# A change to a kernel

A Trainium2 kernel in raw Bass. Each change is traced through the code before it is run; then its result is given, and at the end why.

## The inputs

From the reference program:

~~~python
kernel_name = 'mk_perceiver_d1_seqx_r4_2f5d79'
~~~

The reference program's inputs, by name, type and shape:

~~~text
x: float32 [4, 256, 256]
ctx_1024: float32 [4, 4096, 256]
mask_BxSxS2_fk0: float32 [4, 256, 4096]
L0_xattn_weights: float32 [256, 256]
L0_xattn_bias: float32 [256]
L0_attn_Wq: float32 [256, 256]
L0_attn_Wk: float32 [256, 256]
L0_attn_Wv: float32 [256, 256]
L0_attn_Wout: float32 [256, 256]
L0_attn_bout: float32 [256]
L0_ffn_Wr: float32 [256, 64]
L0_ffn_br: float32 [64]
L0_ffn_Wup: float32 [64, 256, 64]
L0_ffn_bup: float32 [64, 64]
L0_ffn_Wgate: float32 [64, 256, 64]
L0_ffn_bgate: float32 [64, 64]
L0_ffn_Wdown: float32 [64, 64, 256]
L0_ffn_bdown: float32 [64, 256]
~~~

## The kernel

This version passes the check below. Parts that the changes do not touch are left out, as marked.

~~~python
from contextlib import ExitStack
import concourse.bass as bass
from concourse import mybir
F32 = mybir.dt.float32
F32R = mybir.dt.float32r
ALU = mybir.AluOpType
ACT = mybir.ActivationFunctionType
AX = mybir.AxisListType
P = 128
BANK = 512
EPS = 1e-5
def wait(eng, sem, n):
    if isinstance(n, int) and n <= 0:
        return
    eng.wait_ge(sem, n)
def ln_transpose(nc, X, XNT, ident, tag, split=None):
    NT, D = X.shape[1], X.shape[2]
    DC = D // P
    with ExitStack() as ctx:
        def sb(name, shape, dt=F32):
            return ctx.enter_context(nc.sbuf_tensor(f"{tag}_{name}", shape, dt))
        def sem(name):
            return ctx.enter_context(nc.semaphore(f"{tag}_{name}"))
        stats = sb("stats", [P, NT, 6])
        mv = sb("mv", [P, NT, 2])
        vare = sb("vare", [P, NT])
        std = sb("std", [P, NT])
        rstd = sb("rstd", [P, NT])
        newt = sb("newt", [P, NT])
        XN = sb("XN", [P, NT, D])
        psT = [[ctx.enter_context(nc.psum_tensor(f"{tag}_psT{k}_{c}", [P, 2 * P], F32)) for c in range(DC)]
               for k in range(NT // 2)]
        stats_done = sem("stats_done")
        mv_done = sem("mv_done")
        vare_done = sem("vare_done")
        std_done = sem("std_done")
        newton = sem("newton")
        xn_done = sem("xn_done")
# ... lines 39 to 94 left out
    NT, D = X.shape[1], X.shape[2]
    DC = D // P
    with ExitStack() as ctx:
        def sb(name, shape, dt=F32):
            return ctx.enter_context(nc.sbuf_tensor(f"{tag}_{name}", shape, dt))
        def sem(name):
            return ctx.enter_context(nc.semaphore(f"{tag}_{name}"))
        w_raw = sb("w_raw", [P, DC, D])
        w_hi = sb("w_hi", [P, DC, D], F32R)
        w_lo = sb("w_lo", [P, DC, D], F32R)
        at_hi = sb("at_hi", [P, 2, DC, P], F32R)
        at_lo = sb("at_lo", [P, 2, DC, P], F32R)
        bias = sb("bias", [P, D])
        psT = [ctx.enter_context(nc.psum_tensor(f"{tag}_psT{k}", [P, DC, P], F32)) for k in range(2)]
        psO = [ctx.enter_context(nc.psum_tensor(f"{tag}_psO{k}", [P, BANK], F32)) for k in range(2)]
        w_in = sem("w_in")
        bias_in = sem("bias_in")
        whi_done = sem("whi_done")
        wlo_done = sem("wlo_done")
# ... lines 114 to 118 left out
        added = sem("added")
# ... lines 120 to 176 left out
def cross_attention(nc, XNT, ctxT_dram, ctx_dram, mask_dram, bias_dram, ident, O):
    TEMP = 0.72
    B, D, SK = ctxT_dram.shape
    DC = D // P
# ... lines 181 to 183 left out
    NQ = mask_dram.shape[1] // P
# ... lines 185 to 187 left out
    with ExitStack() as ctx:
        def sb(name, shape, dt=F32):
            return ctx.enter_context(nc.sbuf_tensor(f"xa_{name}", shape, dt))
        def ps(name, shape):
            return ctx.enter_context(nc.psum_tensor(f"xa_{name}", shape, F32))
        def sem(name):
            return ctx.enter_context(nc.semaphore(f"xa_{name}"))
# ... lines 195 to 200 left out
        S = sb("S", [P, NJ, NQ, KB])
        probs = sb("probs", [P, 2, NQ, KB])
# ... lines 203 to 206 left out
        bias = sb("bias", [P, D])
# ... lines 208 to 212 left out
        rinv = sb("rinv", [P, NQ])
        olo = sb("olo", [P, NQ, D])
        psS = [ps(f"psS{q}", [P, KB]) for q in range(NQ)]
        psP = [ps(f"psP{q}", [P, KC, P]) for q in range(NQ)]
        psO = [ps(f"psO{q}", [P, 2 * D]) for q in range(NQ)]
# ... lines 218 to 220 left out
        bias_in = sem("bias_in")
        khi_done = sem("khi_done")
        klo_done = sem("klo_done")
        vhi_done = sem("vhi_done")
        vlo_done = sem("vlo_done")
# ... lines 226 to 231 left out
        exp_done = sem("exp_done")
        masked = sem("masked")
        pT_done = sem("pT_done")
        phi_done = sem("phi_done")
        plo_done = sem("plo_done")
        pv_done = sem("pv_done")
        rowsum_done = sem("rowsum_done")
        rinv_done = sem("rinv_done")
# ... lines 240 to 257 left out
            def turn(i, scoring, weighing):
                for j in range(NJ):
                    if scoring:
                        wait(sp, khi_done, blocks(i, j - 2))
                        wait(sp, klo_done, blocks(i, j - 2))
                        sp.dma_start(keysT_raw[:, j % 2], ctxT_v[i, :, :, j * KB:(j + 1) * KB]).then_inc(keysT_in[j % 2], 16)
                    if weighing:
                        wait(sp, vhi_done, blocks(i - 1, j - 2))
                        wait(sp, vlo_done, blocks(i - 1, j - 2))
                        sp.dma_start(vals_raw[:, j % 2], ctx_v[i - 1, j]).then_inc(vals_in[j % 2], 16)
                        wait(sp, masked, tiles(i - 1, j - 2, NQ - 1))
                        sp.dma_start(mask[:, j % 2], mask_v[i - 1, :, :, j * KB:(j + 1) * KB]).then_inc(mask_in[j % 2], 16)
# ... lines 270 to 315 left out
        def _(dve):
# ... lines 317 to 363 left out
            def turn(i, scoring, weighing):
# ... lines 365 to 386 left out
        def _(pool):
            def apply_mask(b, j):
                pool.wait_ge(mask_in[j % 2], slot_loads(b, j))
                for q in range(NQ):
                    pool.wait_ge(exp_done, tiles(b, j, q))
                    nc.gpsimd.tensor_tensor(probs[:, j % 2, q, :], probs[:, j % 2, q, :], mask[:, j % 2, q, :],
                                            ALU.mult).then_inc(masked, 1)
            def split_values(b, j):
                pool.wait_ge(vhi_done, blocks(b, j))
                nc.gpsimd.tensor_tensor(vals[:, j % 2, :, 1, :], vals_raw[:, j % 2],
                                        vals[:, j % 2, :, 0, :].bitcast(F32), ALU.subtract).then_inc(vlo_done, 1)
            def turn(i, scoring, weighing):
                if weighing:
                    for j in range(NJ):
                        apply_mask(i - 1, j)
                        if scoring:
                            split_values(i - 1, j)
            turns(pool, turn)
        @block.tensor
        def _(pe):
            def transpose_probs(b, j):
                for q in range(NQ):
                    pe.wait_ge(masked, tiles(b, j, q))
                    wait(pe, phi_done, tiles(b, j - 1, q))
                    wait(pe, plo_done, tiles(b, j - 1, q))
# ... lines 412 to 427 left out
            def weigh(b, j):
                pe.wait_ge(vlo_done, blocks(b, j))
                for q in range(NQ):
                    pe.wait_ge(plo_done, tiles(b, j, q))
                    if j == 0:
                        wait(pe, o_done, NQ * b)
                    for c in range(KC):
                        wide_first = j == 0 and c == 0
                        for wide in ((True, False) if wide_first else (False, True)):
                            if wide:
                                last = nc.tensor.matmul(psO[q][:], pT_hi[:, q, c, :], vals[:, j % 2, c, :, :],
                                                        start=wide_first, stop=(j == NJ - 1 and c == KC - 1),
                                                        skip_group_check=True)
                            else:
                                last = nc.tensor.matmul(psO[q][:, 0:D], pT_lo[:, q, c, :], vals[:, j % 2, c, 0, :],
                                                        start=False, stop=False, skip_group_check=True)
                    last.then_inc(pv_done, 1)
            def turn(i, scoring, weighing):
                for j in range(NJ):
                    if weighing:
                        transpose_probs(i - 1, j)
                    if scoring:
                        scores(i, j)
# ... lines 451 to 467 stand in the diff
        def sem(name):
            return ctx.enter_context(nc.semaphore(f"sa_{name}"))
# ... lines 470 to 504 stand in the diff
        v_done = sem("v_done")
        qkhi_done = sem("qkhi_done")
        qklo_done = sem("qklo_done")
        vhi_done = sem("vhi_done")
        vlo_done = sem("vlo_done")
        turned = sem("turned")
        kT_done = sem("kT_done")
        qz_done = sem("qz_done")
        smax_done = sem("smax_done")
        max_done = sem("max_done")
        mhi_done = sem("mhi_done")
        mlo_done = sem("mlo_done")
        m_turned = sem("m_turned")
        mT_done = sem("mT_done")
        st_done = sem("st_done")
        exp_done = sem("exp_done")
        phi_done = sem("phi_done")
        plo_done = sem("plo_done")
        pv_done = sem("pv_done")
        aT_done = sem("aT_done")
        back_done = sem("back_done")
# ... lines 526 to 669 stand in the diff
                        last = nc.tensor.matmul(ps, x[:, c, t * P:(t + 1) * P], w[:, c, cols],
# ... lines 671 to 742 stand in the diff
    DC = D // P
    T = NT * P
    E = 64
    NG = 64
    TQ = T // NG
    BUDGET = TQ * 16
    NC = w["up_gate"].shape[0]
    HT = T // 2
    TH = T // BANK
    BIG = 3.0e38
    with ExitStack() as ctx:
        def sb(name, shape, dt=F32, ctx=ctx):
            return ctx.enter_context(nc.sbuf_tensor(f"ff_{name}", shape, dt))
        def sem(name, ctx=ctx):
            return ctx.enter_context(nc.semaphore(f"ff_{name}"))
# ... lines 758 to 761 left out
        with ExitStack() as one:
            def sb1(name, shape, dt=F32):
                return sb(name, shape, dt, one)
            def sem1(name):
                return sem(name, one)
# ... lines 767 to 774 left out
            w_raw = sb1("w_raw", [P, 2, 2, DC, P])
            w_hi = sb1("w_hi", [P, 2, 2, DC, P], F32R)
            w_lo = sb1("w_lo", [P, 2, 2, DC, P], F32R)
# ... lines 778 to 787 left out
            ones = sb1("ones", [P, P])
# ... lines 789 to 799 left out
            whi_done = sem1("whi_done")
            wlo_done = sem1("wlo_done")
# ... lines 802 to 843 left out
            def _(act):
# ... lines 845 to 848 left out
                def gates(c, s):
                    act.wait_ge(up_done, c + 1)
                    nc.scalar.activation(G[:, bass.ds(c, 1), :].rearrange("p a t -> p (a t)"), psU[:], ACT.Silu,
                                         bias=bup[:, bass.ds(c, 1)]).then_inc(silu_done, 1)
# ... lines 853 to 1097 left out
        with ExitStack() as two:
# ... lines 1099 to 1150 left out
            def _(dve):
                def row(c):
                    return G[:, bass.ds(c, 1), :].rearrange("p a t -> p (a t)")
                def scale(c, s):
# ... lines 1155 to 1182 left out
            def _(act):
                def turn(c, s):
                    act.wait_ge(d_in[s], 8 * (c - s) + 16)
                    wait(act, down_done, c - 1)
                    nc.scalar.activation(d_hi[:, s], d_raw[:, s], ACT.Copy).then_inc(dhi_done, 1)
                    act.wait_ge(scaled, c + 1)
                    row = G[:, bass.ds(c, 1), :].rearrange("p a t -> p (a t)")
                    nc.scalar.activation(h_hi[:, s], row, ACT.Copy).then_inc(hhi_done, 1)
# ... lines 1191 to 1198 left out
                nc.scalar.activation(outT[:, 0, BANK:T], psOut[0][1][:], ACT.Copy).then_inc(outT_done, 1)
            @block.gpsimd
            def _(pool):
                def turn(c, s):
                    pool.wait_ge(dhi_done, c + 1)
                    nc.gpsimd.tensor_tensor(d_lo[:, s], d_raw[:, s], d_hi[:, s].bitcast(F32), ALU.subtract).then_inc(dlo_done, 1)
# ... lines 1205 to 1209 left out
            def _(pe):
# ... lines 1211 to 1215 left out
                def turn(s, c, last_one=False):
                    pe.wait_ge(dlo_done, c + 1)
                    pe.wait_ge(hhi_done, c + 1)
                    for n, (a, b) in enumerate(((d_hi, h_hi), (d_lo, h_hi), (d_hi, h_lo))):
                        if n == 2:
                            pe.wait_ge(hlo_done, c + 1)
                        for d in range(DC):
                            for h in range(TH):
                                last = nc.tensor.matmul(psOut[d][h][:], a[:, s, d * P:(d + 1) * P],
                                                        b[:, s, h * BANK:(h + 1) * BANK],
                                                        start=False, stop=(last_one and n == 2))
                    last.then_inc(all_done if last_one else down_done, 1)
# ... lines 1228 to 1231 left out
                turn(0, NC - 2)
                turn(1, NC - 1, last_one=True)
                pe.wait_ge(outT_done, 2 * DC)
                for t in range(NT):
                    wait(pe, x_done, t - 3)
                    for d in range(DC):
                        last = nc.tensor.transpose(psX[t % 4][:, d * P:(d + 1) * P], outT[:, d, t * P:(t + 1) * P], ident[:])
                    last.then_inc(x_turned, 1)
def perceiver_kernel(nc, x, ctx_, ctxT, mask, xw, xb, wqkv, wout, bout, ident_c, pick_c, ffn, out, stages=9):
    B, S, D = x.shape
    NT = B * S // P
    with ExitStack() as ctx:
        X = ctx.enter_context(nc.sbuf_tensor("X", [P, NT, D], F32))
        ident = ctx.enter_context(nc.sbuf_tensor("ident", [P, P], F32))
        x_in = ctx.enter_context(nc.semaphore("x_in"))
        out_done = ctx.enter_context(nc.semaphore("out_done"))
        x_v = x.rearrange("b (q p) d -> p (b q) d", p=P)
        out_v = out.rearrange("b (q p) d -> p (b q) d", p=P)
        with nc.Block() as block:
            @block.sync
            def _(sp):
                sp.dma_start(X[:], x_v).then_inc(x_in, 16)
                sp.dma_start(ident[:], ident_c).then_inc(x_in, 16)
                sp.wait_ge(x_in, 32)
        with nc.sbuf_tensor("O", [P, NT, D], F32) as O:
            with nc.sbuf_tensor("XNT1", [P, D // P, NT * P], F32) as XNT:
# ... lines 1258 to 1268 stand in the diff
                ln_transpose(nc, X, None, ident, "ln3", split=(xT_hi, xT_lo))
                routed_ffn(nc, X, xT_hi, xT_lo, ffn, out_v, ident)
            return
        with nc.Block() as block:
            @block.sync
            def _(sp):
                sp.dma_start(out_v, X[:]).then_inc(out_done, 16)
                sp.wait_ge(out_done, 16)
FFN_INPUTS = ("router", "router_bias", "up_bias", "gate_bias", "diag", "tq_of", "up_gate", "down", "down_bias")
def kernel(**inputs):
# ... lines 1279 to 1284 left out
    E, D, H = ffn("Wup").shape
    NC = E * H // P
    EC = P // H
    heads = 16
    tokens = i["x"].shape[0] * i["x"].shape[1]
    pick = np.zeros((P, heads), np.float32)
    for h in range(heads):
        pick[h, h] = pick[heads + h, h] = 1
# ... lines 1293 to 1326 left out
~~~

## The check

Each version is built for the chip and then run in the instruction-level simulator with its race detector on. The run must end, and the outputs must be finite and agree with the reference within bounds. A version can fail by a data race, a semaphore race, a deadlock, NaN or inf, wrong values, a read of memory that it has not written, or a refusal by the build. The simulator fills memory that was never written with NaN and refuses most reads of bytes that still belong to an earlier tile.

## Change 1, to the kernel above

~~~diff
--- before.py
+++ after.py
@@ -451,17 +451,25 @@
                     if weighing:
                         weigh(i - 1, j)
             turns(pe, turn)
-def self_attention(nc, XNT, wqkv_dram, pick_dram, ident, O):
+def self_attention(nc, X, wqkv_dram, pick_dram, wout_dram, bout_dram, ident):
     HEADS, DH = 16, 16
-    DC = XNT.shape[1]
-    D = DC * P
+    NT, D = X.shape[1], X.shape[2]
+    DC = D // P
     SQ = 2 * P
     NQ = SQ // P
-    B = XNT.shape[2] // SQ
+    B = NT // NQ
     PAIRS = HEADS // 2
+    QUADS = HEADS // 4
     ROWS = 4 * DH
     SCALE = float(DH) ** -0.5
     RING = 3
+    PHI_LAG, PV_LAG, COPY_LAG, BACK_LAG, NORM_LAG = 1, 3, 5, 6, 7
+    SLOTS = HEADS + 6
+    TURN_O, TURN_X, PROJECT_O, QK = 0, 1, 2, (3, 4)
+    TURN_QK = (7, 9, 12, 16)
+    MAXIMA = (8, 10, 13, 17)
+    VALUES = 15
+    TURN_M = 20
     with ExitStack() as ctx:
         def sb(name, shape, dt=F32):
             return ctx.enter_context(nc.sbuf_tensor(f"sa_{name}", shape, dt))
@@ -470,35 +478,61 @@
         w_raw = sb("w_raw", [P, DC, 3 * D])
         w_hi = sb("w_hi", [P, DC, 3 * D], F32R)
         w_lo = sb("w_lo", [P, DC, 3 * D], F32R)
+        wo_raw = sb("wo_raw", [P, DC, D])
+        wo_hi = sb("wo_hi", [P, DC, D], F32R)
+        wo_lo = sb("wo_lo", [P, DC, D], F32R)
+        bias = sb("bias", [P, 1, D])
         pick = sb("pick", [P, HEADS])
         sel = sb("sel", [P, HEADS, P], F32R)
         identr = sb("identr", [P, P], F32R)
+        stats = sb("stats", [P, NT, 6])
+        mv = sb("mv", [P, NT, 2])
+        vare = sb("vare", [P, NT])
+        std = sb("std", [P, NT])
+        rstd = sb("rstd", [P, NT])
+        newt = sb("newt", [P, NT])
+        XN = sb("XN", [P, NQ, D])
         x_hi = sb("x_hi", [P, DC, SQ], F32R)
         x_lo = sb("x_lo", [P, DC, SQ], F32R)
         q4 = sb("q4", [P, NQ, HEADS, 4, DH], F32R)
         k4 = sb("k4", [P, NQ, HEADS, 4, DH], F32R)
-        v4 = sb("v4", [P, NQ, HEADS, ROWS], F32R)
+        v4 = sb("v4", [P, NQ, HEADS, 2 * ROWS], F32R)
         qz = sb("qz", [P, HEADS, SQ], F32R)
         kT = sb("kT", [P, PAIRS, SQ], F32R)
         negmax = sb("negmax", [P, NQ, HEADS])
-        one = sb("one", [P, 1, 1])
         mz = sb("mz", [P, NQ, P], F32R)
         mT = sb("mT", [P, SQ], F32R)
         probs = sb("probs", [P, RING, NQ, SQ])
         p_hi = sb("p_hi", [P, RING, NQ, SQ], F32R)
         p_lo = sb("p_lo", [P, RING, NQ, SQ], F32R)
         aT = sb("aT", [P, 2, SQ])
-        rinv = sb("rinv", [P, 2, HEADS // 2])
-        num = sb("num", [P, 2, HEADS // 2, DH])
+        rinv = sb("rinv", [P, NQ * 4])
+        num = sb("num", [P, NQ * 4, DH])
+        O = sb("O", [P, NQ, D])
+        oT_hi = sb("oT_hi", [P, DC, SQ], F32R)
+        oT_lo = sb("oT_lo", [P, DC, SQ], F32R)
         bank = [ctx.enter_context(nc.psum_tensor(f"sa_bank{k}", [P, BANK], F32)) for k in range(8)]
-        psQK, psV, psT, psM = bank[0:2], bank[2], bank[3:5], bank[2]
-        psS, psO, psB, psE = bank[0:2], bank[3:5], bank[0:2], bank[5:8]
+        psX, psOT, psP = bank[0], bank[2], bank[1]
+        psQK, psV, psT, psS = bank[0:2], bank[2], bank[0:2], bank[0:2]
+        psE, psO, psB = bank[3:5], bank[5], bank[6:8]
+        psM = psE[0]
         w_in = sem("w_in")
+        wo_in = sem("wo_in")
+        bias_in = sem("bias_in")
         pick_in = sem("pick_in")
         whi_done = sem("whi_done")
         wlo_done = sem("wlo_done")
+        wohi_done = sem("wohi_done")
+        wolo_done = sem("wolo_done")
         constants = sem("constants")
-        one_done = sem("one_done")
+        stats_done = sem("stats_done")
+        mv_done = sem("mv_done")
+        vare_done = sem("vare_done")
+        std_done = sem("std_done")
+        newton = sem("newton")
+        xn_done = sem("xn_done")
+        biased = sem("biased")
+        xturned = sem("xturned")
         xhi_done = sem("xhi_done")
         xlo_done = sem("xlo_done")
         qk_done = sem("qk_done")
@@ -526,144 +560,234 @@
         rinv_done = sem("rinv_done")
         num_done = sem("num_done")
         norm_done = sem("norm_done")
+        oturned = sem("oturned")
+        othi_done = sem("othi_done")
+        otlo_done = sem("otlo_done")
+        projected = sem("projected")
+        added = sem("added")
+        CONSTANTS = 6
+        ROUNDS = NQ * PAIRS
         def turns(eng, turn):
-            turn(0)
-            with eng.Fori(1, B) as b:
-                turn(b)
+            turn(0, True, False, False)
+            turn(1, True, True, False)
+            with eng.Fori(2, B) as i:
+                turn(i, True, True, True)
+            turn(B, False, True, True)
+            turn(B + 1, False, False, True)
         def ring_free(b, h):
             return HEADS * b + (h + 1 - RING if h >= RING else 0)
-        PV_LAG = 3
-        COPY_LAG = PV_LAG + 2
-        BACK_LAG = PV_LAG + 3
-        SLOTS = 2 * (PAIRS - 1) + BACK_LAG + 1
-        GROUP = PAIRS // 2
+        def maxima_so_far(i):
+            return ROUNDS * (min(i, B) if isinstance(i, int) else i)
+        def rounds_of(k):
+            for u in range(QUADS):
+                for half in range(2):
+                    if k == MAXIMA[u] + half:
+                        for t in range(NQ):
+                            yield 4 * u + 2 * half + t, t, 2 * u + half
         block = ctx.enter_context(nc.Block())
         @block.sync
         def _(sp):
             sp.dma_start(w_raw[:], wqkv_dram.rearrange("(c p) n -> p c n", p=P)).then_inc(w_in, 16)
             sp.dma_start(pick[:], pick_dram).then_inc(pick_in, 16)
+            sp.dma_start(wo_raw[:], wout_dram.rearrange("(c p) n -> p c n", p=P)).then_inc(wo_in, 16)
+            sp.dma_start(bias[:], bout_dram.rearrange("(a b n) -> a b n", a=1, b=1).to_broadcast([P, 1, D])).then_inc(bias_in, 16)
         @block.gpsimd
         def _(pool):
             nc.gpsimd.memset(qz[:].bitcast(F32), 0.0).then_inc(constants, 1)
             nc.gpsimd.memset(mz[:].bitcast(F32), 0.0).then_inc(constants, 1)
-            nc.gpsimd.memset(one[:], 1.0).then_inc(one_done, 1)
-            pool.wait_ge(one_done, 1)
-            def turn(b):
-                for h in range(HEADS):
-                    r = h % RING
-                    pool.wait_ge(exp_done, HEADS * b + h + 1)
-                    wait(pool, pv_done, ring_free(b, h))
-                    nc.gpsimd.tensor_tensor(p_hi[:, r], probs[:, r], one[:].to_broadcast([P, NQ, SQ]), ALU.mult).then_inc(phi_done, 1)
+            for s in range(2):
+                other = slice((1 - s) * ROWS, (2 - s) * ROWS)
+                nc.gpsimd.memset(v4[:, :, s::2, other].bitcast(F32), 0.0)
+                ones = slice(s * ROWS + 2 * DH, (s + 1) * ROWS)
+                last = nc.gpsimd.memset(v4[:, :, s::2, ones].bitcast(F32), 1.0)
+                last.then_inc(constants, 1)
+            pool.wait_ge(bias_in, 16)
+            def turn(i, prepare, heads, project):
+                if prepare:
+                    pool.wait_ge(xn_done, NQ * (i + 1))
+                    x = X[:, bass.ds(NQ * i, NQ), :]
+                    nc.gpsimd.tensor_tensor(x, x, bias[:].to_broadcast([P, NQ, D]), ALU.add).then_inc(biased, 1)
+                if heads:
+                    b = i - 1
+                    for h in range(HEADS):
+                        r = h % RING
+                        pool.wait_ge(phi_done, HEADS * b + h + 1)
+                        wait(pool, pv_done, ring_free(b, h))
+                        nc.gpsimd.tensor_tensor(p_lo[:, r], probs[:, r], p_hi[:, r].bitcast(F32),
+                                                ALU.subtract).then_inc(plo_done, 1)
             turns(pool, turn)
         @block.scalar
         def _(act):
+            act.wait_ge(vare_done, 1)
+            nc.scalar.activation(std[:], vare[:], ACT.Sqrt).then_inc(std_done, 1)
             act.wait_ge(w_in, 16)
             nc.scalar.activation(w_hi[:], w_raw[:], ACT.Copy).then_inc(whi_done, 1)
-            def turn(b):
-                wait(act, qk_done, NQ * b)
-                wait(act, v_done, b)
-                nc.scalar.activation(x_hi[:], XNT[:, :, bass.ds(b * SQ, SQ)], ACT.Copy).then_inc(xhi_done, 1)
-                for t in range(NQ):
-                    act.wait_ge(qk_done, NQ * b + t + 1)
-                    wait(act, turned, PAIRS * b)
-                    for half, (x4, slots) in enumerate(((q4, slice(0, 2)), (k4, slice(0, 4, 2)))):
-                        src = psQK[t][:, half * D:(half + 1) * D].rearrange("p (h a d) -> p h a d", a=1, d=DH)
-                        nc.scalar.activation(x4[:, t, :, slots, :], src.to_broadcast([P, HEADS, 2, DH]),
-                                             ACT.Copy).then_inc(qkhi_done, 1)
-                act.wait_ge(v_done, b + 1)
-                wait(act, pv_done, HEADS * b)
-                nc.scalar.activation(v4[:, :, :, 0:DH], psV[:].rearrange("p (t h d) -> p t h d", t=NQ, d=DH),
-                                     ACT.Copy).then_inc(vhi_done, 1)
-                for u in range(PAIRS // 2):
-                    act.wait_ge(turned, PAIRS * b + 2 * u + 2)
-                    if isinstance(b, int) and b == 0 and u == 0:
-                        act.wait_ge(constants, 3)
-                    for s in range(2):
-                        rows = slice(ROWS * s, ROWS * (s + 1))
-                        nc.scalar.activation(qz[rows, 4 * u + s:4 * u + s + 3:2, :],
-                                             psT[1][rows, :].rearrange("p (g q) -> p g q", g=2),
-                                             ACT.Copy).then_inc(qz_done, 1)
-                act.wait_ge(m_turned, b + 1)
-                nc.scalar.activation(mT[:], psM[:, 0:SQ], ACT.Copy).then_inc(mT_done, 1)
+            def turn(i, prepare, heads, project):
                 for k in range(SLOTS):
-                    if k < HEADS:
+                    if heads and k < HEADS:
+                        b = i - 1
                         act.wait_ge(st_done, HEADS * b + k + 1)
                         wait(act, plo_done, ring_free(b, k))
-                        nc.scalar.activation(probs[:, k % RING], psE[k % RING][:].rearrange("p (t q) -> p t q", t=NQ),
+                        nc.scalar.activation(probs[:, k % RING], psE[k % 2][:].rearrange("p (t q) -> p t q", t=NQ),
                                              ACT.Exp, scale=SCALE).then_inc(exp_done, 1)
+                    if heads and 0 <= k - PHI_LAG < HEADS:
+                        b, h = i - 1, k - PHI_LAG
+                        act.wait_ge(exp_done, HEADS * b + h + 1)
+                        wait(act, pv_done, ring_free(b, h))
+                        nc.scalar.activation(p_hi[:, h % RING], probs[:, h % RING], ACT.Copy).then_inc(phi_done, 1)
                     g, odd = divmod(k - COPY_LAG, 2)
-                    if 0 <= g < PAIRS and not odd:
+                    if heads and 0 <= g < PAIRS and not odd:
+                        b = i - 1
                         act.wait_ge(pv_done, HEADS * b + 2 * g + 2)
                         wait(act, back_done, PAIRS * b + g - 1)
+                        nc.scalar.activation(aT[:, g % 2, :], psO[:, 0:SQ], ACT.Copy).then_inc(aT_done, 1)
+                    if project and k == TURN_O:
+                        act.wait_ge(oturned, i - 1)
+                        nc.scalar.activation(oT_hi[:], psOT[:].rearrange("p (c q) -> p c q", c=DC), ACT.Copy).then_inc(othi_done, 1)
+                    if prepare and k == TURN_X:
+                        act.wait_ge(xturned, i + 1)
+                        nc.scalar.activation(x_hi[:], psX[:].rearrange("p (c q) -> p c q", c=DC), ACT.Copy).then_inc(xhi_done, 1)
+                    if prepare and k in QK:
+                        t = QK.index(k)
+                        act.wait_ge(qk_done, NQ * i + t + 1)
+                        for half, (x4, slots) in enumerate(((q4, slice(0, 2)), (k4, slice(0, 4, 2)))):
+                            src = psQK[t][:, half * D:(half + 1) * D].rearrange("p (h a d) -> p h a d", a=1, d=DH)
+                            nc.scalar.activation(x4[:, t, :, slots, :], src.to_broadcast([P, HEADS, 2, DH]),
+                                                 ACT.Copy).then_inc(qkhi_done, 1)
+                    if prepare and k in TURN_QK:
+                        u = TURN_QK.index(k)
+                        act.wait_ge(turned, PAIRS * i + 2 * u + 2)
+                        if isinstance(i, int) and i == 0 and u == 0:
+                            act.wait_ge(constants, CONSTANTS)
                         for s in range(2):
-                            nc.scalar.activation(aT[ROWS * s:ROWS * (s + 1), g % 2, :],
-                                                 psO[g % 2][0:ROWS, s * SQ:(s + 1) * SQ], ACT.Copy).then_inc(aT_done, 1)
+                            rows = slice(ROWS * s, ROWS * (s + 1))
+                            nc.scalar.activation(qz[rows, 4 * u + s:4 * u + s + 3:2, :],
+                                                 psT[1][rows, :].rearrange("p (g q) -> p g q", g=2),
+                                                 ACT.Copy).then_inc(qz_done, 1)
+                    if prepare and k == SLOTS - 2:
+                        act.wait_ge(v_done, i + 1)
+                        wait(act, pv_done, HEADS * i)
+                        for s in range(2):
+                            nc.scalar.activation(v4[:, :, s::2, s * ROWS:s * ROWS + DH],
+                                                 psV[:].rearrange("p (t g s d) -> p t g s d", t=NQ, s=2, d=DH)[:, :, :, s, :],
+                                                 ACT.Copy).then_inc(vhi_done, 1)
+                if prepare:
+                    act.wait_ge(m_turned, i + 1)
+                    nc.scalar.activation(mT[:], psM[:, 0:SQ], ACT.Copy).then_inc(mT_done, 1)
+                if isinstance(i, int) and i == 0:
+                    act.wait_ge(wo_in, 16)
+                    nc.scalar.activation(wo_hi[:], wo_raw[:], ACT.Copy).then_inc(wohi_done, 1)
             turns(act, turn)
         @block.vector
         def _(dve):
+            def statistics():
+                for t in range(NT):
+                    nc.vector.bn_stats(stats[:, t, :], X[:, t, :]).then_inc(stats_done, 1)
+                for t in range(NT):
+                    dve.wait_ge(stats_done, t + 1)
+                    nc.vector.bn_aggr(mv[:, t, :], stats[:, t, :]).then_inc(mv_done, 1)
+                dve.wait_ge(mv_done, NT)
+                nc.vector.tensor_scalar(vare[:], mv[:, :, 1], EPS, None, ALU.add).then_inc(vare_done, 1)
+                dve.wait_ge(std_done, 1)
+                nc.vector.reciprocal(rstd[:], std[:]).then_inc(newton, 1)
+                dve.wait_ge(newton, 1)
+                nc.vector.tensor_tensor(newt[:], rstd[:], rstd[:], ALU.mult).then_inc(newton, 1)
+                dve.wait_ge(newton, 2)
+                nc.vector.tensor_tensor(newt[:], newt[:], vare[:], ALU.mult).then_inc(newton, 1)
+                dve.wait_ge(newton, 3)
+                nc.vector.tensor_scalar(newt[:], newt[:], -0.5, 1.5, ALU.mult, ALU.add).then_inc(newton, 1)
+                dve.wait_ge(newton, 4)
+                nc.vector.tensor_tensor(rstd[:], rstd[:], newt[:], ALU.mult).then_inc(newton, 1)
+                dve.wait_ge(newton, 5)
+            def layernorm(b):
+                wait(dve, xturned, b)
+                for t in range(NQ):
+                    nc.vector.tensor_scalar(XN[:, t, :], X[:, bass.ds(NQ * b + t, 1), :].rearrange("p a d -> p (a d)"),
+                                            mv[:, bass.ds(NQ * b + t, 1), 0], rstd[:, bass.ds(NQ * b + t, 1)],
+                                            ALU.subtract, ALU.mult).then_inc(xn_done, 1)
+            def normalize(b, quad):
+                n = QUADS * b + quad + 1
+                dve.wait_ge(back_done, PAIRS * b + 2 * quad + 2)
+                out = psB[quad % 2][:].rearrange("p (n r) -> p n r", r=ROWS)
+                wait(dve, norm_done, n - 1)
+                nc.vector.reciprocal(rinv[:], out[:, :, 2 * DH]).then_inc(rinv_done, 1)
+                nc.vector.tensor_reduce(num[:], out[:, :, 0:2 * DH].rearrange("p n (u d) -> p n d u", u=2),
+                                        AX.X, ALU.add).then_inc(num_done, 1)
+                wait(dve, oturned, b)
+                dve.wait_ge(rinv_done, n)
+                dve.wait_ge(num_done, n)
+                dst = O[:, :, quad * 4 * DH:(quad + 1) * 4 * DH].rearrange("p t (h d) -> p t h d", d=DH)
+                scale = rinv[:].rearrange("p (t h a) -> p t h a", t=NQ, a=1).to_broadcast([P, NQ, 4, DH])
+                nc.vector.tensor_tensor(dst, num[:].rearrange("p (t h) d -> p t h d", t=NQ), scale, ALU.mult).then_inc(norm_done, 1)
             nc.vector.tensor_copy(identr[:], ident[:]).then_inc(constants, 1)
             dve.wait_ge(pick_in, 16)
             nc.vector.tensor_copy(sel[:], pick[:].rearrange("p (h a) -> p h a", a=1).to_broadcast([P, HEADS, P])).then_inc(constants, 1)
-            nc.vector.memset(v4[:, :, :, 2 * DH:ROWS].bitcast(F32), 1.0).then_inc(constants, 1)
-            dve.wait_ge(whi_done, 1)
-            nc.vector.tensor_tensor(w_lo[:], w_raw[:], w_hi[:].bitcast(F32), ALU.subtract).then_inc(wlo_done, 1)
-            def normalize(b, grp):
-                dve.wait_ge(back_done, PAIRS * b + GROUP * (grp + 1))
-                for t in range(NQ):
-                    out = psB[t][:].rearrange("p (h r) -> p h r", r=ROWS)
-                    n = NQ * (2 * b + grp) + t + 1
-                    nc.vector.reciprocal(rinv[:, t], out[:, :, 2 * DH]).then_inc(rinv_done, 1)
-                    nc.vector.tensor_reduce(num[:, t], out[:, :, 0:2 * DH].rearrange("p h (u d) -> p h d u", u=2),
-                                            AX.X, ALU.add).then_inc(num_done, 1)
-                for t in range(NQ):
-                    n = NQ * (2 * b + grp) + t + 1
-                    dve.wait_ge(rinv_done, n)
-                    dve.wait_ge(num_done, n)
-                    cols = slice(grp * GROUP * 2 * DH, (grp + 1) * GROUP * 2 * DH)
-                    dst = O[:, bass.ds(NQ * b + t, 1), cols].rearrange("p a (h d) -> p (a h) d", d=DH)
-                    scale = rinv[:, t].rearrange("p (h a) -> p h a", a=1).to_broadcast([P, 2 * GROUP, DH])
-                    nc.vector.tensor_tensor(dst, num[:, t], scale, ALU.mult).then_inc(norm_done, 1)
-            def turn(b):
-                dve.wait_ge(xhi_done, b + 1)
-                nc.vector.tensor_tensor(x_lo[:], XNT[:, :, bass.ds(b * SQ, SQ)], x_hi[:].bitcast(F32),
-                                        ALU.subtract).then_inc(xlo_done, 1)
-                for t in range(NQ):
-                    dve.wait_ge(qkhi_done, 2 * (NQ * b + t) + 2)
-                    for half, (x4, hi, slots) in enumerate(((q4, 0, slice(2, 4)), (k4, 0, slice(1, 4, 2)))):
-                        src = psQK[t][:, half * D:(half + 1) * D].rearrange("p (h a d) -> p h a d", a=1, d=DH)
-                        nc.vector.tensor_tensor(x4[:, t, :, slots, :], src.to_broadcast([P, HEADS, 2, DH]),
-                                                x4[:, t, :, hi:hi + 1, :].bitcast(F32).to_broadcast([P, HEADS, 2, DH]),
-                                                ALU.subtract).then_inc(qklo_done, 1)
-                dve.wait_ge(vhi_done, b + 1)
-                nc.vector.tensor_tensor(v4[:, :, :, DH:2 * DH], psV[:].rearrange("p (t h d) -> p t h d", t=NQ, d=DH),
-                                        v4[:, :, :, 0:DH].bitcast(F32), ALU.subtract).then_inc(vlo_done, 1)
-                for u in range(PAIRS // 2):
-                    dve.wait_ge(turned, PAIRS * b + 2 * u + 1)
-                    nc.vector.tensor_copy(kT[:, 2 * u:2 * u + 2, :], psT[0][:].rearrange("p (g k) -> p g k", g=2)).then_inc(kT_done, 1)
-                for n in range(NQ * PAIRS):
-                    t, g = divmod(n, PAIRS)
-                    dve.wait_ge(smax_done, NQ * PAIRS * b + n + 1)
-                    nc.vector.tensor_reduce(negmax[:, t, 2 * g:2 * g + 2], psS[n % 2][:].rearrange("p (h k) -> p h k", h=2),
-                                            AX.X, ALU.max, negate=True).then_inc(max_done, 1)
-                dve.wait_ge(max_done, NQ * PAIRS * (b + 1))
-                wait(dve, m_turned, b)
-                nc.vector.tensor_copy(mz[:, :, 0:HEADS], negmax[:]).then_inc(mhi_done, 1)
-                dve.wait_ge(mhi_done, b + 1)
-                nc.vector.tensor_tensor(mz[:, :, HEADS:2 * HEADS], negmax[:], mz[:, :, 0:HEADS].bitcast(F32),
-                                        ALU.subtract).then_inc(mlo_done, 1)
-                for h in range(HEADS):
-                    dve.wait_ge(phi_done, HEADS * b + h + 1)
-                    nc.vector.tensor_tensor(p_lo[:, h % RING], probs[:, h % RING], p_hi[:, h % RING].bitcast(F32),
-                                            ALU.subtract).then_inc(plo_done, 1)
-                    if h == 2 * (GROUP - 1) + BACK_LAG + 1:
-                        normalize(b, 0)
-                normalize(b, 1)
+            def turn(i, prepare, heads, project):
+                if isinstance(i, int) and i == 0:
+                    statistics()
+                if prepare:
+                    layernorm(i)
+                if isinstance(i, int) and i == 0:
+                    dve.wait_ge(whi_done, 1)
+                    nc.vector.tensor_tensor(w_lo[:], w_raw[:], w_hi[:].bitcast(F32), ALU.subtract).then_inc(wlo_done, 1)
+                for k in range(SLOTS):
+                    if project and k == TURN_O:
+                        dve.wait_ge(othi_done, i - 1)
+                        nc.vector.tensor_tensor(oT_lo[:], psOT[:].rearrange("p (c q) -> p c q", c=DC), oT_hi[:].bitcast(F32),
+                                                ALU.subtract).then_inc(otlo_done, 1)
+                    if prepare and k == TURN_X:
+                        dve.wait_ge(xhi_done, i + 1)
+                        nc.vector.tensor_tensor(x_lo[:], psX[:].rearrange("p (c q) -> p c q", c=DC), x_hi[:].bitcast(F32),
+                                                ALU.subtract).then_inc(xlo_done, 1)
+                    if project and k == PROJECT_O:
+                        b = i - 2
+                        dve.wait_ge(projected, b + 1)
+                        dve.wait_ge(biased, b + 1)
+                        x = X[:, bass.ds(NQ * b, NQ), :]
+                        nc.vector.tensor_tensor(x, psP[:].rearrange("p (t e) -> p t e", t=NQ), x, ALU.add).then_inc(added, 1)
+                    if prepare and k in QK:
+                        t = QK.index(k)
+                        dve.wait_ge(qkhi_done, 2 * (NQ * i + t) + 2)
+                        for half, (x4, hi, slots) in enumerate(((q4, 0, slice(2, 4)), (k4, 0, slice(1, 4, 2)))):
+                            src = psQK[t][:, half * D:(half + 1) * D].rearrange("p (h a d) -> p h a d", a=1, d=DH)
+                            nc.vector.tensor_tensor(x4[:, t, :, slots, :], src.to_broadcast([P, HEADS, 2, DH]),
+                                                    x4[:, t, :, hi:hi + 1, :].bitcast(F32).to_broadcast([P, HEADS, 2, DH]),
+                                                    ALU.subtract).then_inc(qklo_done, 1)
+                    if prepare and k in TURN_QK:
+                        u = TURN_QK.index(k)
+                        dve.wait_ge(turned, PAIRS * i + 2 * u + 1)
+                        nc.vector.tensor_copy(kT[:, 2 * u:2 * u + 2, :], psT[0][:].rearrange("p (g k) -> p g k", g=2)).then_inc(kT_done, 1)
+                    if prepare:
+                        for n, t, g in rounds_of(k):
+                            dve.wait_ge(smax_done, ROUNDS * i + n + 1)
+                            nc.vector.tensor_reduce(negmax[:, t, 2 * g:2 * g + 2],
+                                                    psS[n % 2][:].rearrange("p (h k) -> p h k", h=2),
+                                                    AX.X, ALU.max, negate=True).then_inc(max_done, 1)
+                    if prepare and k == MAXIMA[-1] + 1:
+                        dve.wait_ge(max_done, ROUNDS * (i + 1))
+                        wait(dve, m_turned, i)
+                        nc.vector.tensor_copy(mz[:, :, 0:HEADS], negmax[:]).then_inc(mhi_done, 1)
+                        dve.wait_ge(mhi_done, i + 1)
+                        nc.vector.tensor_tensor(mz[:, :, HEADS:2 * HEADS], negmax[:], mz[:, :, 0:HEADS].bitcast(F32),
+                                                ALU.subtract).then_inc(mlo_done, 1)
+                    quad, off = divmod(k - NORM_LAG - 2, 4)
+                    if heads and 0 <= quad < QUADS and off == 0:
+                        normalize(i - 1, quad)
+                    if prepare and k == SLOTS - 1:
+                        dve.wait_ge(vhi_done, 2 * (i + 1))
+                        for s in range(2):
+                            nc.vector.tensor_tensor(v4[:, :, s::2, s * ROWS + DH:s * ROWS + 2 * DH],
+                                                    psV[:].rearrange("p (t g s d) -> p t g s d", t=NQ, s=2, d=DH)[:, :, :, s, :],
+                                                    v4[:, :, s::2, s * ROWS:s * ROWS + DH].bitcast(F32),
+                                                    ALU.subtract).then_inc(vlo_done, 1)
+                if isinstance(i, int) and i == 0:
+                    dve.wait_ge(wohi_done, 1)
+                    nc.vector.tensor_tensor(wo_lo[:], wo_raw[:], wo_hi[:].bitcast(F32), ALU.subtract).then_inc(wolo_done, 1)
             turns(dve, turn)
         @block.tensor
         def _(pe):
-            pe.wait_ge(constants, 5)
-            pe.wait_ge(wlo_done, 1)
-            def project(b, t, ps, cols):
+            pe.wait_ge(constants, CONSTANTS)
+            def project_qkv(t, ps, cols):
                 n = 0
                 for x, w in ((x_hi, w_hi), (x_lo, w_hi), (x_hi, w_lo)):
                     for c in range(DC):
@@ -671,72 +795,114 @@
                                                 start=(n == 0), stop=(n == 3 * DC - 1), skip_group_check=True)
                         n += 1
                 return last
-            def turn(b):
-                pe.wait_ge(xlo_done, b + 1)
-                wait(pe, norm_done, 2 * NQ * b)
-                for t in range(NQ):
-                    project(b, t, psQK[t][:], slice(0, 2 * D)).then_inc(qk_done, 1)
-                for t in range(NQ):
-                    last = project(b, t, psV[:, t * D:(t + 1) * D], slice(2 * D, 3 * D))
-                last.then_inc(v_done, 1)
-                pe.wait_ge(qklo_done, 2 * NQ * (b + 1))
-                wait(pe, aT_done, 2 * PAIRS * b)
-                for u in range(PAIRS // 2):
-                    for half, x4 in enumerate((k4, q4)):
-                        wait(pe, (kT_done, qz_done)[half], (1, 2)[half] * ((PAIRS // 2) * b + u))
-                        for g in range(2):
-                            for t in range(NQ):
-                                pair = x4[:, t, 4 * u + 2 * g:4 * u + 2 * g + 2].rearrange("p h a d -> p (h a d)")
-                                last = nc.tensor.transpose(psT[half][:, (NQ * g + t) * P:(NQ * g + t + 1) * P].bitcast(F32R),
-                                                           pair, identr[:])
-                        last.then_inc(turned, 1)
-                for n in range(NQ * PAIRS):
-                    t, g = divmod(n, PAIRS)
-                    pe.wait_ge(kT_done, (PAIRS // 2) * b + g // 2 + 1)
-                    pe.wait_ge(qz_done, PAIRS * b + 2 * (g // 2) + 2)
-                    wait(pe, max_done, NQ * PAIRS * b + n - 1)
-                    for s in range(2):
-                        last = nc.tensor.matmul(psS[n % 2][:, s * SQ:(s + 1) * SQ], qz[:, 2 * g + s, t * P:(t + 1) * P],
-                                                kT[:, g, :], start=True, stop=True)
-                    last.then_inc(smax_done, 1)
-                pe.wait_ge(mlo_done, b + 1)
-                pe.wait_ge(vlo_done, b + 1)
-                for t in range(NQ):
-                    last = nc.tensor.transpose(psM[:, t * P:(t + 1) * P].bitcast(F32R), mz[:, t, :], identr[:])
-                last.then_inc(m_turned, 1)
-                pe.wait_ge(mT_done, b + 1)
+            def turn(i, prepare, heads, project):
                 for k in range(SLOTS):
-                    if k < HEADS:
-                        h = k
-                        wait(pe, exp_done, ring_free(b, h))
+                    if heads and k < HEADS:
+                        b, h = i - 1, k
+                        if k == 0:
+                            pe.wait_ge(mT_done, b + 1)
+                        wait(pe, exp_done, HEADS * b + h - 1)
                         for t in range(NQ):
-                            ps = psE[h % RING][:, t * SQ:(t + 1) * SQ]
+                            ps = psE[h % 2][:, t * SQ:(t + 1) * SQ]
                             nc.tensor.matmul(ps, kT[:, h // 2, t * P:(t + 1) * P], qz[:, h, :], start=True, stop=False)
                             last = nc.tensor.matmul(ps, sel[:, h, :], mT[:], start=False, stop=True)
                         last.then_inc(st_done, 1)
-                    h = k - PV_LAG
-                    if 0 <= h < HEADS:
+                    if project and k == TURN_O:
+                        b = i - 2
+                        pe.wait_ge(norm_done, QUADS * (b + 1))
+                        wait(pe, vlo_done, 2 * (min(i, B) if isinstance(i, int) else i))
+                        for c in range(DC):
+                            for t in range(NQ):
+                                last = nc.tensor.transpose(psOT[:, c * SQ + t * P:c * SQ + (t + 1) * P],
+                                                           O[:, t, c * P:(c + 1) * P], ident[:])
+                        last.then_inc(oturned, 1)
+                    if prepare and k == TURN_X:
+                        pe.wait_ge(xn_done, NQ * (i + 1))
+                        wait(pe, max_done, ROUNDS * i)
+                        for c in range(DC):
+                            for t in range(NQ):
+                                last = nc.tensor.transpose(psX[:, c * SQ + t * P:c * SQ + (t + 1) * P],
+                                                           XN[:, t, c * P:(c + 1) * P], ident[:])
+                        last.then_inc(xturned, 1)
+                    if project and k == PROJECT_O:
+                        b = i - 2
+                        pe.wait_ge(otlo_done, b + 1)
+                        if isinstance(i, int) and i == 2 or not isinstance(i, int):
+                            pe.wait_ge(wolo_done, 1)
+                        wait(pe, max_done, maxima_so_far(i))
+                        for t in range(NQ):
+                            n = 0
+                            for a, w in ((oT_hi, wo_hi), (oT_lo, wo_hi), (oT_hi, wo_lo)):
+                                for c in range(DC):
+                                    last = nc.tensor.matmul(psP[:, t * D:(t + 1) * D], a[:, c, t * P:(t + 1) * P], w[:, c, :],
+                                                            start=(n == 0), stop=(n == 3 * DC - 1))
+                                    n += 1
+                        last.then_inc(projected, 1)
+                    if prepare and k in QK:
+                        t = QK.index(k)
+                        pe.wait_ge(xlo_done, i + 1)
+                        if t == 0 and isinstance(i, int) and i == 0:
+                            pe.wait_ge(wlo_done, 1)
+                        if t == 1 and project:
+                            pe.wait_ge(added, i - 1)
+                        project_qkv(t, psQK[t][:], slice(0, 2 * D)).then_inc(qk_done, 1)
+                    if prepare and k in TURN_QK:
+                        u = TURN_QK.index(k)
+                        pe.wait_ge(qklo_done, 2 * NQ * (i + 1))
+                        wait(pe, max_done, ROUNDS * i + 4 * u)
+                        for half, x4 in enumerate((k4, q4)):
+                            for g in range(2):
+                                for t in range(NQ):
+                                    pair = x4[:, t, 4 * u + 2 * g:4 * u + 2 * g + 2].rearrange("p h a d -> p (h a d)")
+                                    last = nc.tensor.transpose(
+                                        psT[half][:, (NQ * g + t) * P:(NQ * g + t + 1) * P].bitcast(F32R), pair, identr[:])
+                            last.then_inc(turned, 1)
+                    if prepare:
+                        for n, t, g in rounds_of(k):
+                            pe.wait_ge(kT_done, QUADS * i + g // 2 + 1)
+                            pe.wait_ge(qz_done, 2 * QUADS * i + 2 * (g // 2) + 2)
+                            wait(pe, max_done, ROUNDS * i + n - 1)
+                            for s in range(2):
+                                last = nc.tensor.matmul(psS[n % 2][:, s * SQ:(s + 1) * SQ], qz[:, 2 * g + s, t * P:(t + 1) * P],
+                                                        kT[:, g, :], start=True, stop=True)
+                            last.then_inc(smax_done, 1)
+                    if prepare and k == VALUES:
+                        if project:
+                            pe.wait_ge(otlo_done, i - 1)
+                        for t in range(NQ):
+                            last = project_qkv(t, psV[:, t * D:(t + 1) * D], slice(2 * D, 3 * D))
+                        last.then_inc(v_done, 1)
+                    if heads and 0 <= k - PV_LAG < HEADS:
+                        b, h = i - 1, k - PV_LAG
+                        g = h // 2
                         pe.wait_ge(plo_done, HEADS * b + h + 1)
+                        if h == 0:
+                            pe.wait_ge(vlo_done, 2 * (b + 1))
                         if h % 2 == 0:
-                            wait(pe, aT_done, 2 * (PAIRS * b + h // 2 - 1))
-                        n = 0
+                            wait(pe, aT_done, PAIRS * b + g)
+                        n = 4 * (h % 2)
                         for part in (p_hi, p_lo):
                             for t in range(NQ):
-                                last = nc.tensor.matmul(psO[(h // 2) % 2][0:ROWS, (h % 2) * SQ:(h % 2 + 1) * SQ],
-                                                        v4[:, t, h, :], part[:, h % RING, t, :],
-                                                        start=(n == 0), stop=(n == 3))
+                                last = nc.tensor.matmul(psO[:, 0:SQ], v4[:, t, h, :], part[:, h % RING, t, :],
+                                                        start=(n == 0), stop=(n == 7))
                                 n += 1
                         last.then_inc(pv_done, 1)
                     g, odd = divmod(k - BACK_LAG, 2)
-                    if 0 <= g < PAIRS and not odd:
-                        pe.wait_ge(aT_done, 2 * (PAIRS * b + g + 1))
-                        if g % GROUP == 0:
-                            pe.wait_ge(max_done, NQ * PAIRS * (b + 1))
-                            wait(pe, norm_done, NQ * (2 * b + g // GROUP))
+                    if heads and 0 <= g < PAIRS and not odd:
+                        b = i - 1
+                        pe.wait_ge(aT_done, PAIRS * b + g + 1)
+                        if g % 2 == 0:
+                            wait(pe, norm_done, QUADS * b + g // 2 - 1)
                         for t in range(NQ):
-                            last = nc.tensor.transpose(psB[t][:, (g % GROUP) * P:(g % GROUP + 1) * P],
+                            last = nc.tensor.transpose(psB[(g // 2) % 2][:, (2 * t + g % 2) * P:(2 * t + g % 2 + 1) * P],
                                                        aT[:, g % 2, t * P:(t + 1) * P], ident[:])
                         last.then_inc(back_done, 1)
+                    if prepare and k == TURN_M:
+                        pe.wait_ge(mlo_done, i + 1)
+                        wait(pe, exp_done, HEADS * i)
+                        for t in range(NQ):
+                            last = nc.tensor.transpose(psM[:, t * P:(t + 1) * P].bitcast(F32R), mz[:, t, :], identr[:])
+                        last.then_inc(m_turned, 1)
             turns(pe, turn)
 def routed_ffn(nc, X, xT_hi, xT_lo, w, out_v, ident):
     NT, D = X.shape[1], X.shape[2]
@@ -1258,11 +1424,8 @@
                 ln_transpose(nc, X, XNT, ident, "ln1")
                 cross_attention(nc, XNT, ctxT, ctx_, mask, xb, ident, O)
             project_add(nc, X, O, xw, None, ident, "xo")
-            if stages > 1:
-                with nc.sbuf_tensor("XNT2", [P, D // P, NT * P], F32) as XNT:
-                    ln_transpose(nc, X, XNT, ident, "ln2")
-                    self_attention(nc, XNT, wqkv, pick_c, ident, O)
-                project_add(nc, X, O, wout, bout, ident, "so")
+        if stages > 1:
+            self_attention(nc, X, wqkv, pick_c, wout, bout, ident)
         if stages > 2:
             with nc.sbuf_tensor("xT_hi", [P, D // P, NT * P], F32R) as xT_hi, \
                     nc.sbuf_tensor("xT_lo", [P, D // P, NT * P], F32R) as xT_lo:
~~~

### Trace

1. The diff, in order.
   - Signature and constants: takes X, adds lags, SLOTS = 22, TURN_QK = (7, 9, 12, 16), MAXIMA = (8, 10, 13, 17), VALUES = 15, TURN_M = 20.
   - Buffers: wo_*, bias, layernorm scratch, XN, O, oT_* are new; v4 widens to 128 columns; psX, psQK[0], psT[0], psS[0] share bank 0; psP, psQK[1], psT[1], psS[1] share bank 1; psOT and psV share bank 2; psE is banks 3-4, psO bank 5, psB banks 6-7; psM is psE[0].
   - Semaphores: layernorm, bias, projection and output-transpose ones are added.
   - turns: a three-stage pipeline over B + 2 turns; rounds_of schedules score maxima.
   - sync: loads wo_raw and bias. pool: memsets, bias add, p_lo. scalar: Sqrt, p_hi, drains. vector: statistics, layernorm, lo parts, maxima, normalize, add. tensor: all stages interleaved by slot.
   - Caller: ln2 and project_add around self_attention are removed.

2. Constants. Pool increments `constants` for qz, mz and once per s (two), and Vector twice, for identr and sel: 6. PE and ACT wait for CONSTANTS = 6, the full total, so no subset of increments can meet the wait. In the s loop the "other" memset carries no increment, but the "ones" memset behind it does. Each Pool core works through its own partitions in turn, and completion needs all eight cores, so the earlier memset has finished too. Closed.

3. v4 layout. With s = 0, hi is 0:16, lo 16:32, ones 32:64 and zeros 64:128. With s = 1, zeros are 0:64, hi 64:80, lo 80:96 and ones 96:128. All 128 columns are written. psO takes eight matmuls per head pair, n = 0..3 for the even head and 4..7 for the odd; only n = 0 starts. Nothing else uses bank 5. Sound.

4. Layernorm start, turn 0. Vector issues bn_stats, bn_aggr and vare, then waits std_done 1. ACT waits vare_done 1, which nothing on ACT blocks. Newton counts run 1 to 5, each waited for. layernorm(0) writes XN with xn_done = 2. Pool adds bias into X only after xn_done 2, so the LN reads come first. ACT's w_hi follows Sqrt, then w_lo follows on Vector. No cycle here.

5. Turn 0, PE slots 0 to 7.
   - k = 1: waits xn_done 2 (reached), writes bank 0, xturned = 1. ACT copies x_hi, Vector forms x_lo, xlo_done = 1.
   - k = 3 and 4: psQK[0] (bank 0) is written after xlo_done 1, so psX's readers are finished. ACT waits qk_done 1 and 2; Vector brings qklo_done to 4.
   - k = 7: u = 0. PE waits qklo_done 2·NQ·1 = 4; max_done threshold 0 is skipped. It transposes k4 then q4: turned = 2. Vector copies kT (kT_done 1), ACT copies qz (qz_done 2).

6. Slot 8. rounds_of(8): MAXIMA[0] + 0 = 8, so n = 0 (t 0, g 0) and n = 1 (t 1, g 0). PE waits kT_done ≥ 1, qz_done ≥ 2, and max_done thresholds -1 and 0 are skipped. smax_done = 2. Vector reduces both: max_done = 2.

7. Slot 9. 9 is in TURN_QK with u = 1, and MAXIMA[0] + 1 = 9 as well. Which comes first on PE? The code places `if prepare and k in TURN_QK:` before the `for n, t, g in rounds_of(k):` block. PE therefore first meets
   `pe.wait_ge(qklo_done, 2 * NQ * (i + 1))`, satisfied with 4, and then
   `wait(pe, max_done, ROUNDS * i + 4 * u)`, which is max_done ≥ 0 + 4 = 4.
   Only rounds 0 and 1 have been issued. Rounds 2 and 3 are those of slot 9 itself, n = 4·0 + 2·1 + t, and stand behind this wait on PE.

8. Can another engine raise max_done to 4? It is incremented only by Vector's tensor_reduce in the rounds_of loop. Vector at k = 9 first does `dve.wait_ge(turned, PAIRS * i + 2 * u + 1)` = 3, while turned is 2 and its next increment lies behind PE's blocked wait. Even past that, n = 2 needs smax_done ≥ 3, and smax_done is 2. ACT at k = 9 waits turned ≥ 4. PE waits for Vector's max_done, and Vector waits for PE's turned: a cycle. Python unrolls turn 0 with i = 0, so the threshold is the literal 4 and is not skipped.

9. Is the collision peculiar to u = 1? For u = 2 at k = 12, 8 maxima are needed and rounds 4..7 run at slots 10 and 11. For u = 3 at k = 16, 12 are needed and rounds 8..11 run at 13 and 14. Only slot 9 overlaps the second half of its predecessor's maxima. One stuck wait suffices.

10. Remaining places, briefly. kT and qz are single copies reused across turns: heads 0..3 are scored at slots 0..3 and rewritten from slot 7; heads 12..15 are scored by slot 15 and rewritten from 16. TensorE matmuls complete in program order by the Trainium skill's "TensorE: Matmul & The Clock Gate", so `turned` covers those reads. psM in bank 3 waits `exp_done, HEADS * i`, and the next scores wait mT_done. Both close. Pool touches qz, mz, v4, bias, X, probs, p_hi and p_lo, all SBUF, so its rule against PSUM is kept.

11. Space: with D = 256 the large buffers are w 18 KiB, wo 6, sel 8, q4 and k4 16, v4 16, qz 16, kT 8, probs and parts 18, plus small ones. This is well below the limit unless X is very large. PSUM uses exactly eight banks. No printed operand suggests a refusal.

12. Weighing. The slot 9 wait in turn 0 needs two maxima whose matmuls come later on the same PE queue. It is met on every schedule, before any head is processed or any output written. Steps 2 to 6 show no race or unwritten read earlier. The forecast is a deadlock: PE at max_done ≥ 4 with the count stuck at 2.

Verdict before the run: it deadlocks (chance of passing: 3 in 100).

### Result

The version deadlocked.

~~~text
DeadlockException: Deadlock detected!
simulate(): machine quiescent with 49 timeline(s) still parked — deadlock:
  core 0 I-3358: parked on SemWait { wait: SyncWait { sync_type: semaphore, id: 161, ant_name: Some("sa_xn_done"), wait_mode: sem_ge_imm, wait_value: Some(4), wait_reg: None }, receive_overhead_ns: 35 }
  core 0 I-3576: parked on SemWait { wait: SyncWait { sync_type: semaphore, id: 172, ant_name: Some("sa_turned"), wait_mode: sem_ge_imm, wait_value: Some(4), wait_reg: None }, receive_overhead_ns: 8 }
[cut]
~~~

## Trying a fix

Steps 7 and 8 found this: I-3576 is ACT's u = 1 wait, `sa_turned` ≥ 4, and I-3358, `sa_xn_done` ≥ 4, is Pool already in turn 1. The rest is cut. Both maxima slots of each quad must precede the next `TURN_QK` slot.

~~~diff
--- before.py
+++ after.py
@@ -468,5 +468,5 @@
     TURN_O, TURN_X, PROJECT_O, QK = 0, 1, 2, (3, 4)
     TURN_QK = (7, 9, 12, 16)
-    MAXIMA = (8, 10, 13, 17)
+    MAXIMA = (7, 10, 13, 17)
     VALUES = 15
     TURN_M = 20
~~~

Rounds 0 to 3 now run in slots 7 and 8, so max_done can reach 4 before slot 9. In slot 7 the transposes stand before the rounds on PE, and ACT's slot 7 needs weighing only from PE's earlier slots, so qz_done can arrive. The bank and reuse waits count rounds, not slots, and stay valid. The remaining risk is a fault in the later turns or the values, which the deadlock would have hidden. Chance of passing: 84 in 100.

The patched version passed the check.

The run confirms that finishing rounds 0 to 3 by slot 8 removes the deadlock; the patched version was not run on a chip. It cures the fault: the order changes and every wait stays. It gives up the one-slot lag from the first transposes to their first maxima, which now share slot 7. Another mend, with `MAXIMA` left at 8, would put the `rounds_of` block before the `TURN_QK` block on both PE and Vector; on PE alone Vector would still block.

## Why change 1 failed

The deciding rule comes from the code: a wait must not stand, on one in-order queue, before the work that alone can lead to its count.

Before the change the rounds stood behind all the transposes, and `psT` shared no bank with `psS`, so no transpose of `k4` or `q4` waited for `max_done`.

The Trainium skill's "Debugging Trainium Hangs" lists unsatisfiable semaphore waits as a cause of hangs, so a chip would hang too (not run).

The trace in hindsight. The forecast was right. Step 7 decided it, by ordering the `TURN_QK` block before `rounds_of` at slot 9, and step 8 closed the cycle by showing that only Vector raises `max_done`. Both hold. The result confirms ACT's `turned` wait from step 8; the stuck count of 2 is recounted from code, not printed. The patched version, which keeps the layout, memsets and bank sharing, settles for the checker the closings in steps 2, 3, 10 and 11.

To carry over. When slot tables schedule producers and consumers on one in-order queue, list for each slot the wait thresholds against the rounds already issued, and where two tables name the same slot, check which block comes first in the body.
